# A change to a kernel

A Trainium2 kernel in raw Bass. Each change is traced through the code before it is run; then its result is given, and at the end why.

## The inputs

From the reference program:

~~~python
kernel_name = 'mk_xattn_seq_d1_seqx_r8_c16d22'
~~~

The reference program's inputs, by name, type and shape:

~~~text
x: float32 [128, 64, 128]
ctx_1024: float32 [128, 64, 128]
mask_BxS2_ff1: float32 [128, 64]
L0_xattn_w_q: float32 [128, 1024]
L0_xattn_w_k: float32 [128, 1024]
L0_xattn_w_v: float32 [128, 1024]
L0_xattn_w_r: float32 [128, 1024]
L0_xattn_mlp_w: float32 [1024, 128]
L0_xattn_u1: float32 [1, 16, 1, 64]
L0_xattn_u2: float32 [1, 16, 1, 64]
L0_xattn_R: float32 [128, 128]
L0_xattn_ln_gamma: float32 [128]
L0_xattn_ln_beta: float32 [128]
~~~

## The kernel

This version passes the check below. Parts that the changes do not touch are left out, as marked.

~~~python
from contextlib import ExitStack
import concourse.bass as bass
from concourse import mybir
def xattn_program(nc, x, h, mask, w_q, w_k, w_v, w_r, mlp_w, u1, u2, R, gamma, beta, out):
    F32, F32R = mybir.dt.float32, mybir.dt.float32r
    ALU = mybir.AluOpType
    ACT = mybir.ActivationFunctionType
    AX = mybir.AxisListType
    B, SEG, MODEL = x.shape
    TOT = h.shape[1]
    NH, D = u1.shape
    XR, HR = SEG // NH, TOT // NH
    NB = NH * D // D
    NC = NB // 2
    PAIRS = B // 2
    HP = PAIRS // 2
    GP = 4
    GROUPS = PAIRS // GP
    BANK = 512
    HALF = 64
    SHRINK = 2.0**-40
    EXP_SCALE = -(1.0 / SHRINK) / D**0.5
    EPS = 1e-5
    WIN = TOT + SEG
    LAG_T, LAG_V = 3, 4
    FIRST = 6
    OUT_SLOT = GROUPS + LAG_V
    NORM_SLOT = OUT_SLOT + 1
    TOKENS = [("tokens", k) for k in (1, 2, 0)]
    FOLD = [("fold", k) for k in range(4)]
    POS = [("pos", (k % XR, k // XR)) for k in range(16)]
    VAL = [("val", (k // 2, k % 2)) for k in range(16)]
    KEYS = [[("key", (g, c)) for c in range(NC)] + [("query", (g, c)) for c in range(NC // 2)] for g in range(2)]
    OUT = [("out", 0)]
    POSVAL = sum(([p, v] for p, v in zip(POS, VAL[4:])), []) + POS[12:]
    BLOCK_START = TOKENS + VAL[:3] + FOLD[:2] + VAL[3:4] + FOLD[2:]
    LOAD_SLOT = GROUPS - 2
    def spread(slots, jobs, over):
        for k, job in enumerate(jobs):
            slots[over[k * len(over) // len(jobs)]].append(job)
    def block_slots(n):
        first = 13 if n == -1 else FIRST
        slots = {i: [] for i in range(first, FIRST + GROUPS)}
        if n == -1:
            slots[13] += BLOCK_START + POSVAL + KEYS[0]
        elif n is None:
            spread(slots, BLOCK_START, range(FIRST, FIRST + 2))
            spread(slots, POSVAL, range(FIRST + 2, LOAD_SLOT))
            spread(slots, KEYS[0], range(LOAD_SLOT, GROUPS))
        if n != NH - 1:
            spread(slots, KEYS[1], range(GROUPS, OUT_SLOT))
        if n != -1:
            slots[OUT_SLOT] += OUT
        return slots
    PROLOGUE, BODY, LAST = block_slots(-1), block_slots(None), block_slots(NH - 1)
    ON_ACT = ("tokens", "fold", "val", "key", "query")
    ON_DVE = ("tokens", "fold", "pos", "key", "query", "out")
    def known(n):
        return isinstance(n, int)
    def stage(n, i, lag):
        g = i - lag
        if g < GROUPS:
            return None if known(n) and n < 0 else (n, g)
        return None if known(n) and n == NH - 1 else (n + 1, g - GROUPS)
    def wait_some(engine, semaphore, count):
        if not known(count) or count > 0:
            engine.wait_ge(semaphore, count)
    def count(slots, kinds, end=None):
        return sum(k in kinds for k, _ in sum(slots.values(), [])[:end])
    ALL = ON_ACT + ON_DVE
    PRO_JOBS, BODY_JOBS = count(PROLOGUE, ALL), count(BODY, ALL)
    PRO_ACT, BODY_ACT = count(PROLOGUE, ON_ACT), count(BODY, ON_ACT)
    PRO_DVE, BODY_DVE = count(PROLOGUE, ON_DVE), count(BODY, ON_DVE)
    RING = 4
    assert BODY_JOBS % RING == 0
    PRO_BANK = -PRO_JOBS % RING
    def jobs_before(n):
        return 0 if known(n) and n < 0 else n * BODY_JOBS + PRO_JOBS
    def act_before(n):
        return 0 if known(n) and n < 0 else n * BODY_ACT + PRO_ACT
    def dve_before(n):
        return 0 if known(n) and n < 0 else n * BODY_DVE + PRO_DVE
    def numbered(slots, first_bank=0):
        at, result = 0, {}
        for i, jobs in slots.items():
            result[i] = [(at + k, (first_bank + at + k) % RING, *job) for k, job in enumerate(jobs)]
            at += len(jobs)
        return result
    def block_of(n):
        return {-1: PROLOGUE, NH - 1: LAST}[n] if known(n) else BODY
    def numbered_block(n):
        return numbered(block_of(n), PRO_BANK if known(n) and n < 0 else 0).items()
    with ExitStack() as ctx:
        def sb(name, shape, dt=F32):
            return ctx.enter_context(nc.sbuf_tensor(name, shape, dt))
        def sem(name):
            return ctx.enter_context(nc.semaphore(name))
        wq = sb("wq", [128, NC * 128])
        wqT = sb("wqT", [128, NC, MODEL])
        wk_hi, wk_lo = sb("wk_hi", [128, NC * 128], F32R), sb("wk_lo", [128, NC * 128], F32R)
        wv_hi, wv_lo = sb("wv_hi", [128, NC * 128], F32R), sb("wv_lo", [128, NC * 128], F32R)
        mlp = sb("mlp", [128, NC, MODEL])
        rT = sb("rT", [128, NH * TOT])
        r_diag = sb("r_diag", [128, 2 * TOT])
        fold_hi, fold_lo = sb("fold_hi", [128, NB * TOT + SEG], F32R), sb("fold_lo", [128, NB * TOT + SEG], F32R)
        u2r = sb("u2r", [128, WIN])
# ... lines 107 to 117 left out
        kT = [sb(f"kT{g}", [128, HP * TOT]) for g in range(2)]
# ... lines 119 to 130 left out
        attT = sb("attT", [128, NC, XR, B])
# ... lines 132 to 134 left out
        psum = ctx.enter_context(nc.psum_tensor("psum", [128, 8, BANK], F32))
        score_bank = [psum[:, k, :] for k in range(2)]
        prob_bank = psum[:, 2, :]
        att_bank = psum[:, 3, :]
        job_bank = [psum[:, 4 + k, :] for k in range(RING)]
        pos_dram = nc.dram_tensor("pos_dram", (NH, B, SEG * TOT), F32, kind="Internal").ap()
        val_dram = nc.dram_tensor("val_dram", (NH, B, TOT * D), F32, kind="Internal").ap()
        u2r_dram = nc.dram_tensor("u2r_dram", (1, NH * TOT), F32, kind="Internal").ap()
        wk_raw, wv_raw, wr_raw = (kT[0][:, k * 1024:(k + 1) * 1024] for k in range(3))
        R_tok = kT[0][:, 3072:3200]
        u1_rows, u2_rows = kT[0][0:NH, 3200:3328], kT[0][0:NH, 3328:3456]
        mask_tok = kT[0][:, 3456:3520]
        wr_twice = kT[1][:, 0:2048]
        RT = kT[1][:, 2048:2176]
        u2r_row = kT[1][0:1, 0:NH * TOT]
        setup_loaded = sem("setup_loaded")
        beta_loaded = sem("beta_loaded")
        ident_zero, ident_ready = sem("ident_zero"), sem("ident_ready")
        pool_fills, dve_fills = sem("pool_fills"), sem("dve_fills")
        weights_high, weights_split = sem("weights_high"), sem("weights_split")
        setup_products, setup_copied = sem("setup_products"), sem("setup_copied")
        u2r_stored = sem("u2r_stored")
        x_loaded, h_loaded, u2r_loaded, res_loaded = sem("x_loaded"), sem("h_loaded"), sem("u2r_loaded"), sem("res_loaded")
        diag_ready, u1_ready = sem("diag_ready"), sem("u1_ready")
        job_done, job_act, job_dve = sem("job_done"), sem("job_act"), sem("job_dve")
        pos_stored, val_stored = [sem(f"pos_stored{k}") for k in range(4)], [sem(f"val_stored{k}") for k in range(4)]
        pos_loaded, val_loaded = [sem(f"pos_loaded{k}") for k in range(4)], [sem(f"val_loaded{k}") for k in range(4)]
        scores_done, scores_added, scores_marked = sem("scores_done"), sem("scores_added"), sem("scores_marked")
        least_done, shift_done, exp_done = sem("least_done"), sem("shift_done"), sem("exp_done")
        inverse_done, weight_done, prob_done = sem("inverse_done"), sem("weight_done"), sem("prob_done")
        transposed, probT_done, values_done = sem("transposed"), sem("probT_done"), sem("values_done")
        att_act, att_dve = sem("att_act"), sem("att_dve")
# ... lines 167 to 169 left out
        NORM_STEPS = 6
        SETUP_LOADS = 11
# ... lines 172 to 174 left out
        def rows(array, n, width):
            return array[:, bass.ds(n * width, width)]
        def key_cols(g, half, c, e):
            view = kT[g][HALF * half:HALF * (half + 1), :].rearrange("k (p t c e) -> k p t c e", t=HR, c=NC, e=2)
            return view[:, :, :, c, e].rearrange("k p t -> k t p")
        def query_cols(g, half, cc, f):
            view = q_diag[g][HALF * half:HALF * (half + 1), :].rearrange(
                "k (p z s c q f) -> k p z s c q f", z=2, s=XR, c=NC // 2, q=2, f=2)
            return view[:, :, half, :, cc, :, f].rearrange("k p s q -> k q s p")
        def att_cols(g, half, f):
            b = HALF * half + GP * g
            return attT[HALF * f:HALF * (f + 1), :, :, b:b + GP].rearrange("k a s b -> k b s a")
        def att_from(half, f):
            view = att_bank[HALF * half:HALF * (half + 1), 0:GP * SEG].rearrange("k (b s a f) -> k b s a f", b=GP, s=XR, f=2)
            return view[:, :, :, :, f]
        def window(tile, width, start, step):
            return bass.AP(tile[:, :].tensor, start, [[width, 128], [step, 4], [1, TOT]])
        block = ctx.enter_context(nc.Block())
        @block.sync
        def _(sp):
# ... lines 195 to 200 left out
            for dst, src in loads:
                sp.dma_start(dst, src).then_inc(setup_loaded, 16)
            sp.dma_start(beta_b[:, :], beta.partition_broadcast(128)).then_inc(beta_loaded, 16)
            def load_tokens(n):
                sp.dma_start(x_tok[:, :], rows(x_rows, n, XR * MODEL)).then_inc(x_loaded, 16)
                sp.dma_start(h_tok[:, :], rows(h_rows, n, HR * MODEL)).then_inc(h_loaded, 16)
            def load_u2r(n):
                sp.dma_start(u2r[:, 0:TOT], u2r_dram[0:1, bass.ds(n * TOT, TOT)].partition_broadcast(128)).then_inc(u2r_loaded, 16)
            def store_jobs(n, slots, jobs):
                for at, _, kind, what in jobs:
                    if kind == "pos":
                        s, ag = what
                        k = s + XR * ag
                        sp.wait_ge(job_dve, dve_before(n) + count(slots, ON_DVE, at + 1))
                        dst = pos_dram[bass.ds(n + 1, 1), :, (16 * s + 4 * ag) * TOT:(16 * s + 4 * ag + 4) * TOT]
                        sp.dma_start(dst.rearrange("o b c -> (o b) c"), pos_out[k % 4][:, :]).then_inc(pos_stored[k % 4], 16)
                    if kind == "val":
                        t, vh = what
                        k = 2 * t + vh
                        sp.wait_ge(job_act, act_before(n) + count(slots, ON_ACT, at + 1))
                        dst = val_dram[bass.ds(n + 1, 1), :, k * BANK:(k + 1) * BANK]
                        sp.dma_start(dst.rearrange("o b c -> (o b) c"), val_out[k % 4][:, :]).then_inc(val_stored[k % 4], 16)
# ... lines 223 to 229 left out
            def load_val(n, g):
                wait_some(sp, values_done, n * GROUPS + (g - 3))
                for half in range(2):
                    b = HALF * half + GP * g
                    src = val_dram[bass.ds(n, 1), b:b + GP, :].rearrange("o p (j d) -> (o j) p d", d=D)
                    sp.dma_start(val_in[g % 4][:, half, :, :], src).then_inc(val_loaded[g % 4], 16)
            load_tokens(0)
            sp.wait_ge(setup_copied, 3)
            sp.dma_start(u2r_dram, u2r_row).then_inc(u2r_stored, 16)
            sp.wait_ge(u2r_stored, 16)
            load_u2r(0)
            def block_program(n):
                slots = block_of(n)
                for i, jobs in numbered_block(n):
                    if i == FIRST and slots is not LAST:
                        load_tokens(n + 1)
                        load_u2r(n + 1)
                    if i == FIRST + 4:
                        sp.dma_start(x_res[:, :], rows(x_rows, n, XR * MODEL)).then_inc(res_loaded, 16)
                    if i == LOAD_SLOT and slots is not LAST:
                        for k in range(4):
                            sp.wait_ge(pos_stored[k], (n + 1) * 64 + 64)
                    if stage(n, i, -2):
                        load_pos(*stage(n, i, -2))
                    if i == GROUPS + 1 and slots is not LAST:
                        for k in range(4):
                            sp.wait_ge(val_stored[k], (n + 1) * 64 + 64)
                    if stage(n, i, 1):
                        load_val(*stage(n, i, 1))
                    store_jobs(n, slots, jobs)
# ... lines 260 to 264 left out
        def _(pool):
# ... lines 266 to 268 left out
            nc.gpsimd.affine_select(out=ident[:, :], in_=ident[:, :], compare_op=ALU.not_equal, fill=1.0, base=0,
                                    pattern=[[-1, 128]], channel_multiplier=1).then_inc(ident_ready, 1)
            nc.gpsimd.memset(r_diag[:, :], 0.0).then_inc(pool_fills, 1)
            nc.gpsimd.memset(power[:, :], -0.5).then_inc(pool_fills, 1)
            nc.gpsimd.memset(epsilon[:, :], EPS).then_inc(pool_fills, 1)
            for g in range(2):
                nc.gpsimd.memset(q_diag[g][:, :], 0.0).then_inc(pool_fills, 1)
            def fill_diag(n):
                nc.gpsimd.tensor_copy(r_diag[0:HALF, 0:TOT], rT[0:HALF, bass.ds(n * TOT, TOT)])
                nc.gpsimd.tensor_copy(r_diag[HALF:, TOT:], rT[HALF:, bass.ds(n * TOT, TOT)]).then_inc(diag_ready, 1)
                pool.wait_ge(diag_ready, n + 1)
            def fill_u1(n):
                nc.gpsimd.tensor_copy(u1_head[:, :], u1s[:, bass.ds(n, 1)]).then_inc(u1_ready, 1)
            pool.wait_ge(setup_copied, 2)
            pool.wait_ge(pool_fills, 5)
            pool.wait_ge(pool_dmas, 16)
            fill_diag(0)
            fill_u1(0)
            def probabilities(n, g):
                pool.wait_ge(weight_done, n * GROUPS + (g + 1))
                p = prob[g % 4][:, :].rearrange("k (p j) -> k p j", j=TOT)
                nc.gpsimd.tensor_tensor(p, p, weight[:, g % 4, :].unsqueeze(2).to_broadcast([128, GP, TOT]),
                                        ALU.mult).then_inc(prob_done, 1)
            def layer_norm(n):
                y3 = y[:, :].rearrange("b (s m) -> b s m", m=MODEL)
# ... lines 294 to 304 left out
                step(6, nc.gpsimd.tensor_tensor(y3, y3, beta_b[:, :].unsqueeze(1).to_broadcast([128, XR, MODEL]), ALU.add))
                pool.wait_ge(norm_steps, n * NORM_STEPS + NORM_STEPS)
                nc.gpsimd.dma_start(rows(out_rows, n, XR * MODEL), y[:, :]).then_inc(pool_dmas, 16)
            def block_program(n):
                slots = block_of(n)
                for i in slots:
                    if i == FIRST and slots is not LAST:
                        pool.wait_ge(prob_done, n * GROUPS + (FIRST - 1))
                        fill_diag(n + 1)
                    if i == FIRST + 4 and slots is not LAST:
                        fill_u1(n + 1)
                    if stage(n, i, 1):
                        probabilities(*stage(n, i, 1))
                    if i == NORM_SLOT and slots is not PROLOGUE:
                        layer_norm(n)
# ... lines 320 to 325 left out
        def _(act):
# ... lines 327 to 332 left out
            for half in range(2):
                last = nc.scalar.activation(mask_i[HALF * half:HALF * (half + 1), :],
                                            psum[0:SEG, 2, 160 + HALF * half:160 + HALF * (half + 1)], ACT.Copy)
            last.then_inc(setup_copied, 1)
            act.wait_ge(setup_products, 2)
            for k in range(4):
                dst = rT[:, :].rearrange("k (x b) -> k x b", b=NB)[:, :, 4 * k:4 * k + 4]
                last = nc.scalar.activation(dst, psum[:, 4 + k, :].rearrange("k (b x) -> k x b", b=4), ACT.Copy)
            last.then_inc(setup_copied, 1)
            act.wait_ge(setup_products, 3)
            for k in range(4):
                last = nc.scalar.activation(u2r_row[:, k * BANK:(k + 1) * BANK], psum[0:1, k, :], ACT.Copy, scale=SHRINK)
            last.then_inc(setup_copied, 1)
            def copy_jobs(n, slots, jobs):
                for at, bank, kind, what in jobs:
                    if kind not in ON_ACT:
                        continue
                    ps = job_bank[bank]
                    act.wait_ge(job_done, jobs_before(n) + (at + 1))
                    if kind == "tokens" and what == 0:
                        nc.scalar.activation(xT[:, :], ps, ACT.Copy)
                        last = nc.scalar.activation(xT_hi[:, :], ps, ACT.Copy)
                    if kind == "tokens" and what > 0:
                        last = nc.scalar.activation(hT_hi[:, (what - 1) * BANK:what * BANK], ps, ACT.Copy)
                    if kind == "fold":
                        last = nc.scalar.activation(fold_hi[:, what * BANK:(what + 1) * BANK], ps, ACT.Copy, scale=SHRINK)
                    if kind == "val":
                        k = 2 * what[0] + what[1]
                        if not isinstance(n, int) or n >= 0 or k >= 4:
                            act.wait_ge(val_stored[k % 4], (n + 1) * 64 + 16 * (k // 4))
                        last = nc.scalar.activation(val_out[k % 4][:, :], ps, ACT.Copy)
                    if kind == "key":
                        g, c = what
                        src = ps.rearrange("k (t z p) -> k t z p", t=HR, z=2)
                        for half in range(2):
                            last = nc.scalar.activation(key_cols(g, half, c, 0), src[0:HALF, :, half, :], ACT.Copy)
                    if kind == "query":
                        g, cc = what
                        if isinstance(n, int) and n < 0:
                            act.wait_ge(pool_fills, 5)
                        act.wait_ge(u1_ready, n + 2)
                        src = ps.rearrange("k (q s z p) -> k q s z p", q=2, s=XR, z=2)
                        for half in range(2):
                            last = nc.scalar.activation(query_cols(g, half, cc, 0), src[0:HALF, :, :, half, :], ACT.Identity,
                                                        bias=u1_head[0:HALF, :], scale=SHRINK)
                    last.then_inc(job_act, 1)
            def block_program(n):
                slots = block_of(n)
                for i, jobs in numbered_block(n):
                    if stage(n, i, LAG_T):
                        m, g = stage(n, i, LAG_T)
                        act.wait_ge(transposed, m * GROUPS + (g + 1))
                        wait_some(act, values_done, m * GROUPS + (g - 1))
                        nc.scalar.activation(probT[g % 2][:, :, :], prob_bank.rearrange("j (p i) -> j p i", p=GP),
                                             ACT.Copy).then_inc(probT_done, 1)
                    if stage(n, i, LAG_V):
                        m, g = stage(n, i, LAG_V)
                        act.wait_ge(values_done, m * GROUPS + (g + 1))
                        if i == OUT_SLOT and slots is not PROLOGUE:
                            act.wait_ge(job_done, jobs_before(n) + count(slots, ALL))
                        for f in range(2):
                            last_copy = nc.scalar.activation(att_cols(g, 0, f), att_from(0, f), ACT.Copy)
                        last_copy.then_inc(att_act, 1)
                    copy_jobs(n, slots, jobs)
                    if stage(n, i, 0):
                        m, g = stage(n, i, 0)
                        act.wait_ge(shift_done, m * GROUPS + (g + 1))
                        for p in range(GP):
                            e = prob[g % 4][:, p * TOT:(p + 1) * TOT]
                            last_exp = nc.scalar.activation(e, e, ACT.Exp, bias=shift[:, g % 4, p:p + 1], scale=EXP_SCALE,
                                                            accum_out=total[:, g % 4, p:p + 1])
                        last_exp.then_inc(exp_done, 1)
# ... lines 405 to 409 left out
        def _(dve):
            nc.vector.memset(fold_hi[:, NB * TOT:].bitcast(F32), 0.0).then_inc(dve_fills, 1)
            nc.vector.memset(fold_lo[:, NB * TOT:].bitcast(F32), 0.0).then_inc(dve_fills, 1)
            nc.vector.memset(u2r[:, TOT:], -1.0).then_inc(dve_fills, 1)
            dve.wait_ge(setup_loaded, 16 * SETUP_LOADS)
            nc.vector.tensor_copy(wr_twice.rearrange("m (b z d) -> m b z d", z=2, d=D),
                                  wr_raw.rearrange("m (b d) -> m b d", d=D).unsqueeze(2).to_broadcast([128, NB, 2, D])).then_inc(weights_high, 1)
            nc.vector.tensor_copy(wk_hi[:, :], wk_raw).then_inc(weights_high, 1)
            nc.vector.tensor_copy(wv_hi[:, :], wv_raw).then_inc(weights_high, 1)
            dve.wait_ge(weights_high, 3)
            nc.vector.tensor_tensor(wk_lo[:, :], wk_raw, wk_hi[:, :].bitcast(F32), ALU.subtract)
            nc.vector.tensor_tensor(wv_lo[:, :], wv_raw, wv_hi[:, :].bitcast(F32), ALU.subtract).then_inc(weights_split, 1)
            def copy_jobs(n, slots, jobs):
                for at, bank, kind, what in jobs:
                    if kind not in ON_DVE or kind == "out":
# ... lines 425 to 463 left out
            def output(n, slots):
                (_, bank, _, _), = numbered(slots)[OUT_SLOT]
                dve.wait_ge(job_done, jobs_before(n) + count(slots, ALL))
                dve.wait_ge(res_loaded, n * 16 + 16)
                dve.wait_ge(pool_dmas, n * 16 + 16)
                nc.vector.tensor_tensor(y[:, :], job_bank[bank], x_res[:, :], ALU.add).then_inc(job_dve, 1)
                dve.wait_ge(job_dve, dve_before(n) + count(slots, ON_DVE))
                for s in range(XR):
                    last_stats = nc.vector.bn_stats(stats[:, s, :], y[:, s * MODEL:(s + 1) * MODEL])
                last_stats.then_inc(stats_done, 1)
                dve.wait_ge(dve_fills, 3)
                dve.wait_ge(stats_done, n + 1)
                for s in range(XR):
                    last_aggr = nc.vector.bn_aggr(mean_var[:, s, :], stats[:, s, :])
                last_aggr.then_inc(aggr_done, 1)
# ... lines 479 to 492 left out
            def row_weights(n, g):
                dve.wait_ge(exp_done, n * GROUPS + (g + 1))
                nc.vector.reciprocal(inverse[:, g % 4, :], total[:, g % 4, :]).then_inc(inverse_done, 1)
                dve.wait_ge(inverse_done, n * GROUPS + (g + 1))
                nc.vector.tensor_tensor(weight[:, g % 4, :], inverse[:, g % 4, :], mask_i[:, GP * g:GP * (g + 1)],
                                        ALU.mult).then_inc(weight_done, 1)
            def block_program(n):
                slots = block_of(n)
                for i, jobs in numbered_block(n):
                    if stage(n, i, 0):
                        scores(*stage(n, i, 0))
                    if stage(n, i, 1):
                        row_weights(*stage(n, i, 1))
                    if stage(n, i, LAG_V):
                        m, g = stage(n, i, LAG_V)
                        dve.wait_ge(values_done, m * GROUPS + (g + 1))
                        if i == OUT_SLOT and slots is not PROLOGUE:
                            dve.wait_ge(job_done, jobs_before(n) + count(slots, ALL))
                        for f in range(2):
                            last_copy = nc.vector.tensor_copy(att_cols(g, 1, f), att_from(1, f))
                        last_copy.then_inc(att_dve, 1)
                    copy_jobs(n, slots, jobs)
                    if i == NORM_SLOT and slots is not PROLOGUE:
                        output(n, slots)
# ... lines 517 to 521 left out
        def _(pe):
# ... lines 523 to 532 left out
            nc.tensor.transpose(psum[:, 2, 144:160], u2_rows, ident[0:NH, 0:NH])
            nc.tensor.transpose(psum[0:SEG, 2, 160:288], mask_tok, ident[:, :]).then_inc(setup_products, 1)
            pe.wait_ge(setup_copied, 1)
            pe.wait_ge(weights_high, 1)
            for b in range(NB):
                last = nc.tensor.matmul(psum[:, 4 + b // 4, 128 * (b % 4):128 * (b % 4 + 1)], wr_twice[:, 128 * b:128 * (b + 1)],
                                        RT, start=True, stop=True)
            last.then_inc(setup_products, 1)
            pe.wait_ge(setup_copied, 2)
            for n in range(NH):
                last = nc.tensor.matmul(psum[0:1, n // 4, 128 * (n % 4):128 * (n % 4 + 1)], u2T[0:D, n:n + 1],
                                        rT[0:D, n * TOT:(n + 1) * TOT], start=True, stop=True)
            last.then_inc(setup_products, 1)
            pe.wait_ge(weights_split, 1)
            pe.wait_ge(pool_fills, 5)
            pe.wait_ge(dve_fills, 3)
            x_parts = xT_hi, xT_lo
            h_parts = hT_hi, hT_lo
            def do_jobs(n, slots, jobs):
                order = sum(slots.values(), [])
                for at, bank, kind, what in jobs:
                    ps = job_bank[bank]
                    if at >= RING:
                        pe.wait_ge(job_act, act_before(n) + count(slots, ON_ACT, at - RING + 1)) \
                            if count(slots, ON_ACT, at - RING + 1) else None
                        pe.wait_ge(job_dve, dve_before(n) + count(slots, ON_DVE, at - RING + 1)) \
                            if count(slots, ON_DVE, at - RING + 1) else None
                    def copied(job):
                        end = order.index(job) + 1
                        pe.wait_ge(job_act, act_before(n) + count(slots, ON_ACT, end))
                        pe.wait_ge(job_dve, dve_before(n) + count(slots, ON_DVE, end))
                    if kind == "tokens":
                        src = x_tok if what == 0 else h_tok
                        pe.wait_ge(x_loaded if what == 0 else h_loaded, (n + 1) * 16 + 16)
                        first = 0 if what == 0 else 4 * (what - 1)
                        for k in range(4):
                            last = nc.tensor.transpose(ps[:, 128 * k:128 * (k + 1)], src[:, 128 * (first + k):128 * (first + k + 1)],
                                                       ident[:, :])
                    if kind == "fold":
                        pe.wait_ge(diag_ready, (n + 1) + 1)
                        for q in range(2):
                            last = nc.tensor.matmul(ps[:, 256 * q:256 * (q + 1)], wqT[:, 2 * what + q, :], r_diag[:, :],
                                                    start=True, stop=True)
                    if kind == "pos":
                        s, ag = what
                        if what == (0, 0):
                            copied(FOLD[-1])
                        start = 4 * ag * TOT + SEG - 1 - 16 * s - 4 * ag
                        last = product(ps.rearrange("b (a j) -> b a j", j=TOT),
                                       [part[:, s * B:(s + 1) * B] for part in x_parts],
                                       [window(part, NB * TOT + SEG, start, TOT - 1) for part in (fold_hi, fold_lo)])
                    if kind == "val":
                        t, vh = what
                        if what == (0, 0):
                            copied(("tokens", 2))
                        last = product(ps, [part[:, t * B:(t + 1) * B] for part in h_parts],
                                       [part[:, vh * BANK:(vh + 1) * BANK] for part in (wv_hi, wv_lo)])
                    if kind == "key":
                        g, c = what
                        last = product(ps.rearrange("k (t z p) -> k t z p", t=HR, z=2),
                                       [part[:, c * 128:(c + 1) * 128] for part in (wk_hi, wk_lo)],
                                       [part[:, :].rearrange("m (t z p) -> m t z p", t=HR, z=2)[:, :, :, HP * g:HP * (g + 1)]
                                        for part in h_parts])
                    if kind == "query":
                        g, cc = what
                        for q in range(2):
                            last = nc.tensor.matmul(ps[:, 256 * q:256 * (q + 1)].rearrange("k (s z p) -> k s z p", s=XR, z=2),
                                                    wq[:, (2 * cc + q) * 128:(2 * cc + q + 1) * 128],
                                                    xT[:, :].rearrange("m (s z p) -> m s z p", s=XR, z=2)[:, :, :, HP * g:HP * (g + 1)],
                                                    start=True, stop=True)
                    if kind == "out":
                        pe.wait_ge(att_act, n * GROUPS + GROUPS)
                        pe.wait_ge(att_dve, n * GROUPS + GROUPS)
                        for s in range(XR):
                            for c in range(NC):
                                last = nc.tensor.matmul(ps[:, MODEL * s:MODEL * (s + 1)], attT[:, c, s, :], mlp[:, c, :],
                                                        start=(c == 0), stop=(c == NC - 1))
                    last.then_inc(job_done, 1)
            def block_program(n):
                slots = block_of(n)
                for i, jobs in numbered_block(n):
                    if stage(n, i, 0):
                        m, g = stage(n, i, 0)
                        half = g * GP // HP
                        if i == GROUPS:
                            end = sum(slots.values(), []).index(KEYS[0][-1]) + 1
                            pe.wait_ge(job_act, act_before(n) + count(slots, ON_ACT, end))
                            pe.wait_ge(job_dve, dve_before(n) + count(slots, ON_DVE, end))
                        wait_some(pe, scores_added, m * GROUPS + (g - 1))
                        for k in range(GP):
                            p = GP * g - HP * half + k
                            last_mm = nc.tensor.matmul(score_bank[g % 2][:, k * TOT:(k + 1) * TOT],
                                                       q_diag[half][:, 128 * p:128 * (p + 1)],
                                                       kT[half][:, TOT * p:TOT * (p + 1)], start=True, stop=True)
                        last_mm.then_inc(scores_done, 1)
                    if stage(n, i, LAG_T):
                        m, g = stage(n, i, LAG_T)
                        pe.wait_ge(prob_done, m * GROUPS + (g + 1))
                        wait_some(pe, probT_done, m * GROUPS + g)
                        for k in range(GP):
                            last_mm = nc.tensor.transpose(prob_bank[:, 128 * k:128 * (k + 1)], prob[g % 4][:, TOT * k:TOT * (k + 1)],
                                                          ident[:, :])
                        last_mm.then_inc(transposed, 1)
                    if i == OUT_SLOT and slots is not PROLOGUE:
                        do_jobs(n, slots, jobs)
                    if stage(n, i, LAG_V):
                        m, g = stage(n, i, LAG_V)
                        pe.wait_ge(probT_done, m * GROUPS + (g + 1))
                        pe.wait_ge(val_loaded[g % 4], m * 128 + 32 * (g // 4 + 1))
                        wait_some(pe, att_act, m * GROUPS + g)
                        wait_some(pe, att_dve, m * GROUPS + g)
                        for k in range(GP):
                            for z in range(2):
                                last_mm = nc.tensor.matmul(att_bank[HALF * z:HALF * (z + 1), SEG * k:SEG * (k + 1)],
                                                           val_in[g % 4][:, z, k, :], probT[g % 2][:, k, SEG * z:SEG * (z + 1)],
                                                           start=True, stop=True)
                        last_mm.then_inc(values_done, 1)
                    if i == FIRST:
                        pe.wait_ge(job_act, act_before(n))
                        pe.wait_ge(job_dve, dve_before(n))
                    if i != OUT_SLOT:
                        do_jobs(n, slots, jobs)
            block_program(-1)
            with pe.Fori(0, NH - 1) as n:
                block_program(n)
            block_program(NH - 1)
_NAMES = ["x", "h", "mask", "w_q", "w_k", "w_v", "w_r", "mlp_w", "u1", "u2", "R", "gamma", "beta"]
def kernel(x, ctx_1024, mask_BxS2_ff1, L0_xattn_w_q, L0_xattn_w_k, L0_xattn_w_v, L0_xattn_w_r, L0_xattn_mlp_w,
# ... lines 661 to 672 left out
    for name, a in zip(_NAMES, given):
        a = np.ascontiguousarray(a)
        arrays[f"in_{name}"] = a
        args.append(nc.dram_tensor(f"in_{name}", a.shape, mybir.dt.from_np(a.dtype), kind="ExternalInput").ap())
    args.append(nc.dram_tensor("out", x.shape, mybir.dt.from_np(x.dtype), kind="ExternalOutput").ap())
# ... lines 678 to 681 left out
~~~

## The check

Each version is built for the chip and then run in the instruction-level simulator with its race detector on. The run must end, and the outputs must be finite and agree with the reference within bounds. A version can fail by a data race, a semaphore race, a deadlock, NaN or inf, wrong values, a read of memory that it has not written, or a refusal by the build. The simulator fills memory that was never written with NaN and refuses most reads of bytes that still belong to an earlier tile. The race detector takes semaphore waits and drains, with what follows from them, as order. Queue order serves between TensorE's matmuls and transposes, except in the row-tile case below; on another engine it does not order a compute instruction's write after an earlier compute instruction's read, whatever the distance. It also counts as data races, when nothing orders them, two engines on one PSUM bank and 32-partition quadrant, reads included; two matmuls from different row tiles of one tiling mode into one bank and quadrant; and two Pool instructions in which different Q7 cores both read or both write the same 16 partitions, the cores being counted from each operand's start partition. A wait on an engine's compute instruction covers its earlier compute instructions. Most reads of SBUF or PSUM bytes last written under another tensor's name are refused, padding included.

## Change 1, to the kernel above

~~~diff
--- before.py
+++ after.py
@@ -22,9 +22,9 @@
     EXP_SCALE = -(1.0 / SHRINK) / D**0.5
     EPS = 1e-5
     WIN = TOT + SEG
-    LAG_T, LAG_V = 3, 4
+    LAG_T, LAG_V, LAG_A = 3, 4, 5
     FIRST = 6
-    OUT_SLOT = GROUPS + LAG_V
+    OUT_SLOT = GROUPS - 1 + LAG_A
     NORM_SLOT = OUT_SLOT + 1
     TOKENS = [("tokens", k) for k in (1, 2, 0)]
     FOLD = [("fold", k) for k in range(4)]
@@ -32,8 +32,15 @@
     VAL = [("val", (k // 2, k % 2)) for k in range(16)]
     KEYS = [[("key", (g, c)) for c in range(NC)] + [("query", (g, c)) for c in range(NC // 2)] for g in range(2)]
     OUT = [("out", 0)]
-    POSVAL = sum(([p, v] for p, v in zip(POS, VAL[4:])), []) + POS[12:]
-    BLOCK_START = TOKENS + VAL[:3] + FOLD[:2] + VAL[3:4] + FOLD[2:]
+    BLOCK_START = TOKENS + FOLD[:1]
+    for k in range(1, 4):
+        BLOCK_START += [VAL[k - 1], FOLD[k]]
+    BLOCK_START += VAL[3:5]
+    others = sum(([a, b] for a, b in zip(KEYS[0], VAL[5:])), []) + KEYS[0][11:]
+    REST = []
+    for k, job in enumerate(POS):
+        REST += [job] if k % 5 == 4 else [job, others.pop(0)]
+    REST += others
     LOAD_SLOT = GROUPS - 2
     def spread(slots, jobs, over):
         for k, job in enumerate(jobs):
@@ -42,13 +49,13 @@
         first = 13 if n == -1 else FIRST
         slots = {i: [] for i in range(first, FIRST + GROUPS)}
         if n == -1:
-            slots[13] += BLOCK_START + POSVAL + KEYS[0]
+            slots[13] += BLOCK_START + REST
         elif n is None:
             spread(slots, BLOCK_START, range(FIRST, FIRST + 2))
-            spread(slots, POSVAL, range(FIRST + 2, LOAD_SLOT))
-            spread(slots, KEYS[0], range(LOAD_SLOT, GROUPS))
+            spread(slots, REST, range(FIRST + 2, GROUPS))
         if n != NH - 1:
             spread(slots, KEYS[1], range(GROUPS, OUT_SLOT))
+            assert HP // GP <= FIRST + 2 and all(j[0] != "pos" for i in slots if LOAD_SLOT <= i for j in slots[i])
         if n != -1:
             slots[OUT_SLOT] += OUT
         return slots
@@ -100,7 +107,6 @@
         wk_hi, wk_lo = sb("wk_hi", [128, NC * 128], F32R), sb("wk_lo", [128, NC * 128], F32R)
         wv_hi, wv_lo = sb("wv_hi", [128, NC * 128], F32R), sb("wv_lo", [128, NC * 128], F32R)
         mlp = sb("mlp", [128, NC, MODEL])
-        rT = sb("rT", [128, NH * TOT])
         r_diag = sb("r_diag", [128, 2 * TOT])
         fold_hi, fold_lo = sb("fold_hi", [128, NB * TOT + SEG], F32R), sb("fold_lo", [128, NB * TOT + SEG], F32R)
         u2r = sb("u2r", [128, WIN])
@@ -135,18 +141,19 @@
         psum = ctx.enter_context(nc.psum_tensor("psum", [128, 8, BANK], F32))
         score_bank = [psum[:, k, :] for k in range(2)]
         prob_bank = psum[:, 2, :]
-        att_bank = psum[:, 3, :]
+        att_bank = [psum[:, 3, k * GP * SEG:(k + 1) * GP * SEG] for k in range(2)]
         job_bank = [psum[:, 4 + k, :] for k in range(RING)]
         pos_dram = nc.dram_tensor("pos_dram", (NH, B, SEG * TOT), F32, kind="Internal").ap()
         val_dram = nc.dram_tensor("val_dram", (NH, B, TOT * D), F32, kind="Internal").ap()
+        rT_dram = nc.dram_tensor("rT_dram", (D, NH * TOT), F32, kind="Internal").ap()
         u2r_dram = nc.dram_tensor("u2r_dram", (1, NH * TOT), F32, kind="Internal").ap()
         wk_raw, wv_raw, wr_raw = (kT[0][:, k * 1024:(k + 1) * 1024] for k in range(3))
         R_tok = kT[0][:, 3072:3200]
         u1_rows, u2_rows = kT[0][0:NH, 3200:3328], kT[0][0:NH, 3328:3456]
         mask_tok = kT[0][:, 3456:3520]
-        wr_twice = kT[1][:, 0:2048]
-        RT = kT[1][:, 2048:2176]
-        u2r_row = kT[1][0:1, 0:NH * TOT]
+        RT = kT[0][:, 3520:3648]
+        u2r_row = kT[1][0:1, NH * TOT:2 * NH * TOT]
+        rT = kT[1][0:D, 0:NH * TOT]
         setup_loaded = sem("setup_loaded")
         beta_loaded = sem("beta_loaded")
         ident_zero, ident_ready = sem("ident_zero"), sem("ident_ready")
@@ -155,7 +162,8 @@
         setup_products, setup_copied = sem("setup_products"), sem("setup_copied")
         u2r_stored = sem("u2r_stored")
         x_loaded, h_loaded, u2r_loaded, res_loaded = sem("x_loaded"), sem("h_loaded"), sem("u2r_loaded"), sem("res_loaded")
-        diag_ready, u1_ready = sem("diag_ready"), sem("u1_ready")
+        rT_stored, diag_loaded = sem("rT_stored"), sem("diag_loaded")
+        u1_ready = sem("u1_ready")
         job_done, job_act, job_dve = sem("job_done"), sem("job_act"), sem("job_dve")
         pos_stored, val_stored = [sem(f"pos_stored{k}") for k in range(4)], [sem(f"val_stored{k}") for k in range(4)]
         pos_loaded, val_loaded = [sem(f"pos_loaded{k}") for k in range(4)], [sem(f"val_loaded{k}") for k in range(4)]
@@ -184,8 +192,8 @@
         def att_cols(g, half, f):
             b = HALF * half + GP * g
             return attT[HALF * f:HALF * (f + 1), :, :, b:b + GP].rearrange("k a s b -> k b s a")
-        def att_from(half, f):
-            view = att_bank[HALF * half:HALF * (half + 1), 0:GP * SEG].rearrange("k (b s a f) -> k b s a f", b=GP, s=XR, f=2)
+        def att_from(g, half, f):
+            view = att_bank[g % 2][HALF * half:HALF * (half + 1), :].rearrange("k (b s a f) -> k b s a f", b=GP, s=XR, f=2)
             return view[:, :, :, :, f]
         def window(tile, width, start, step):
             return bass.AP(tile[:, :].tensor, start, [[width, 128], [step, 4], [1, TOT]])
@@ -206,6 +214,10 @@
                 sp.dma_start(h_tok[:, :], rows(h_rows, n, HR * MODEL)).then_inc(h_loaded, 16)
             def load_u2r(n):
                 sp.dma_start(u2r[:, 0:TOT], u2r_dram[0:1, bass.ds(n * TOT, TOT)].partition_broadcast(128)).then_inc(u2r_loaded, 16)
+            def load_diag(n):
+                for half in range(2):
+                    sp.dma_start(r_diag[HALF * half:HALF * (half + 1), TOT * half:TOT * (half + 1)],
+                                 rT_dram[:, bass.ds(n * TOT, TOT)]).then_inc(diag_loaded, 16)
             def store_jobs(n, slots, jobs):
                 for at, _, kind, what in jobs:
                     if kind == "pos":
@@ -234,6 +246,11 @@
                     src = val_dram[bass.ds(n, 1), b:b + GP, :].rearrange("o p (j d) -> (o j) p d", d=D)
                     sp.dma_start(val_in[g % 4][:, half, :, :], src).then_inc(val_loaded[g % 4], 16)
             load_tokens(0)
+            sp.wait_ge(setup_copied, 2)
+            sp.dma_start(rT_dram, rT).then_inc(rT_stored, 16)
+            sp.wait_ge(pool_fills, 5)
+            sp.wait_ge(rT_stored, 16)
+            load_diag(0)
             sp.wait_ge(setup_copied, 3)
             sp.dma_start(u2r_dram, u2r_row).then_inc(u2r_stored, 16)
             sp.wait_ge(u2r_stored, 16)
@@ -243,6 +260,7 @@
                 for i, jobs in numbered_block(n):
                     if i == FIRST and slots is not LAST:
                         load_tokens(n + 1)
+                        load_diag(n + 1)
                         load_u2r(n + 1)
                     if i == FIRST + 4:
                         sp.dma_start(x_res[:, :], rows(x_rows, n, XR * MODEL)).then_inc(res_loaded, 16)
@@ -273,16 +291,11 @@
             nc.gpsimd.memset(epsilon[:, :], EPS).then_inc(pool_fills, 1)
             for g in range(2):
                 nc.gpsimd.memset(q_diag[g][:, :], 0.0).then_inc(pool_fills, 1)
-            def fill_diag(n):
-                nc.gpsimd.tensor_copy(r_diag[0:HALF, 0:TOT], rT[0:HALF, bass.ds(n * TOT, TOT)])
-                nc.gpsimd.tensor_copy(r_diag[HALF:, TOT:], rT[HALF:, bass.ds(n * TOT, TOT)]).then_inc(diag_ready, 1)
-                pool.wait_ge(diag_ready, n + 1)
             def fill_u1(n):
                 nc.gpsimd.tensor_copy(u1_head[:, :], u1s[:, bass.ds(n, 1)]).then_inc(u1_ready, 1)
-            pool.wait_ge(setup_copied, 2)
+            pool.wait_ge(setup_copied, 1)
             pool.wait_ge(pool_fills, 5)
             pool.wait_ge(pool_dmas, 16)
-            fill_diag(0)
             fill_u1(0)
             def probabilities(n, g):
                 pool.wait_ge(weight_done, n * GROUPS + (g + 1))
@@ -308,9 +321,6 @@
             def block_program(n):
                 slots = block_of(n)
                 for i in slots:
-                    if i == FIRST and slots is not LAST:
-                        pool.wait_ge(prob_done, n * GROUPS + (FIRST - 1))
-                        fill_diag(n + 1)
                     if i == FIRST + 4 and slots is not LAST:
                         fill_u1(n + 1)
                     if stage(n, i, 1):
@@ -336,8 +346,8 @@
             last.then_inc(setup_copied, 1)
             act.wait_ge(setup_products, 2)
             for k in range(4):
-                dst = rT[:, :].rearrange("k (x b) -> k x b", b=NB)[:, :, 4 * k:4 * k + 4]
-                last = nc.scalar.activation(dst, psum[:, 4 + k, :].rearrange("k (b x) -> k x b", b=4), ACT.Copy)
+                dst = rT.rearrange("k (x b) -> k x b", b=NB)[:, :, 4 * k:4 * k + 4]
+                last = nc.scalar.activation(dst, psum[0:D, 4 + k, :].rearrange("k (b x) -> k x b", b=4), ACT.Copy)
             last.then_inc(setup_copied, 1)
             act.wait_ge(setup_products, 3)
             for k in range(4):
@@ -385,13 +395,13 @@
                         wait_some(act, values_done, m * GROUPS + (g - 1))
                         nc.scalar.activation(probT[g % 2][:, :, :], prob_bank.rearrange("j (p i) -> j p i", p=GP),
                                              ACT.Copy).then_inc(probT_done, 1)
-                    if stage(n, i, LAG_V):
-                        m, g = stage(n, i, LAG_V)
+                    if stage(n, i, LAG_A):
+                        m, g = stage(n, i, LAG_A)
                         act.wait_ge(values_done, m * GROUPS + (g + 1))
-                        if i == OUT_SLOT and slots is not PROLOGUE:
+                        if i == GROUPS + LAG_A and slots is not PROLOGUE:
                             act.wait_ge(job_done, jobs_before(n) + count(slots, ALL))
                         for f in range(2):
-                            last_copy = nc.scalar.activation(att_cols(g, 0, f), att_from(0, f), ACT.Copy)
+                            last_copy = nc.scalar.activation(att_cols(g, 0, f), att_from(g, 0, f), ACT.Copy)
                         last_copy.then_inc(att_act, 1)
                     copy_jobs(n, slots, jobs)
                     if stage(n, i, 0):
@@ -412,11 +422,9 @@
             nc.vector.memset(fold_lo[:, NB * TOT:].bitcast(F32), 0.0).then_inc(dve_fills, 1)
             nc.vector.memset(u2r[:, TOT:], -1.0).then_inc(dve_fills, 1)
             dve.wait_ge(setup_loaded, 16 * SETUP_LOADS)
-            nc.vector.tensor_copy(wr_twice.rearrange("m (b z d) -> m b z d", z=2, d=D),
-                                  wr_raw.rearrange("m (b d) -> m b d", d=D).unsqueeze(2).to_broadcast([128, NB, 2, D])).then_inc(weights_high, 1)
             nc.vector.tensor_copy(wk_hi[:, :], wk_raw).then_inc(weights_high, 1)
             nc.vector.tensor_copy(wv_hi[:, :], wv_raw).then_inc(weights_high, 1)
-            dve.wait_ge(weights_high, 3)
+            dve.wait_ge(weights_high, 2)
             nc.vector.tensor_tensor(wk_lo[:, :], wk_raw, wk_hi[:, :].bitcast(F32), ALU.subtract)
             nc.vector.tensor_tensor(wv_lo[:, :], wv_raw, wv_hi[:, :].bitcast(F32), ALU.subtract).then_inc(weights_split, 1)
             def copy_jobs(n, slots, jobs):
@@ -503,13 +511,13 @@
                         scores(*stage(n, i, 0))
                     if stage(n, i, 1):
                         row_weights(*stage(n, i, 1))
-                    if stage(n, i, LAG_V):
-                        m, g = stage(n, i, LAG_V)
+                    if stage(n, i, LAG_A):
+                        m, g = stage(n, i, LAG_A)
                         dve.wait_ge(values_done, m * GROUPS + (g + 1))
-                        if i == OUT_SLOT and slots is not PROLOGUE:
+                        if i == GROUPS + LAG_A and slots is not PROLOGUE:
                             dve.wait_ge(job_done, jobs_before(n) + count(slots, ALL))
                         for f in range(2):
-                            last_copy = nc.vector.tensor_copy(att_cols(g, 1, f), att_from(1, f))
+                            last_copy = nc.vector.tensor_copy(att_cols(g, 1, f), att_from(g, 1, f))
                         last_copy.then_inc(att_dve, 1)
                     copy_jobs(n, slots, jobs)
                     if i == NORM_SLOT and slots is not PROLOGUE:
@@ -533,30 +541,32 @@
             nc.tensor.transpose(psum[:, 2, 144:160], u2_rows, ident[0:NH, 0:NH])
             nc.tensor.transpose(psum[0:SEG, 2, 160:288], mask_tok, ident[:, :]).then_inc(setup_products, 1)
             pe.wait_ge(setup_copied, 1)
-            pe.wait_ge(weights_high, 1)
             for b in range(NB):
-                last = nc.tensor.matmul(psum[:, 4 + b // 4, 128 * (b % 4):128 * (b % 4 + 1)], wr_twice[:, 128 * b:128 * (b + 1)],
+                last = nc.tensor.matmul(psum[0:D, 4 + b // 4, 128 * (b % 4):128 * (b % 4 + 1)], wr_raw[:, D * b:D * (b + 1)],
                                         RT, start=True, stop=True)
             last.then_inc(setup_products, 1)
             pe.wait_ge(setup_copied, 2)
             for n in range(NH):
                 last = nc.tensor.matmul(psum[0:1, n // 4, 128 * (n % 4):128 * (n % 4 + 1)], u2T[0:D, n:n + 1],
-                                        rT[0:D, n * TOT:(n + 1) * TOT], start=True, stop=True)
+                                        rT[:, n * TOT:(n + 1) * TOT], start=True, stop=True)
             last.then_inc(setup_products, 1)
             pe.wait_ge(weights_split, 1)
             pe.wait_ge(pool_fills, 5)
             pe.wait_ge(dve_fills, 3)
             x_parts = xT_hi, xT_lo
             h_parts = hT_hi, hT_lo
+            def bank_free(n, slots, at):
+                for semaphore, kinds, before in ((job_act, ON_ACT, act_before(n)), (job_dve, ON_DVE, dve_before(n))):
+                    if at >= RING:
+                        wait_some(pe, semaphore, before + count(slots, kinds, at - RING + 1))
+                    else:
+                        after = count(BODY, kinds) - count(BODY, kinds, BODY_JOBS - RING + at + 1)
+                        wait_some(pe, semaphore, before - after)
             def do_jobs(n, slots, jobs):
                 order = sum(slots.values(), [])
                 for at, bank, kind, what in jobs:
                     ps = job_bank[bank]
-                    if at >= RING:
-                        pe.wait_ge(job_act, act_before(n) + count(slots, ON_ACT, at - RING + 1)) \
-                            if count(slots, ON_ACT, at - RING + 1) else None
-                        pe.wait_ge(job_dve, dve_before(n) + count(slots, ON_DVE, at - RING + 1)) \
-                            if count(slots, ON_DVE, at - RING + 1) else None
+                    bank_free(n, slots, at)
                     def copied(job):
                         end = order.index(job) + 1
                         pe.wait_ge(job_act, act_before(n) + count(slots, ON_ACT, end))
@@ -569,7 +579,7 @@
                             last = nc.tensor.transpose(ps[:, 128 * k:128 * (k + 1)], src[:, 128 * (first + k):128 * (first + k + 1)],
                                                        ident[:, :])
                     if kind == "fold":
-                        pe.wait_ge(diag_ready, (n + 1) + 1)
+                        pe.wait_ge(diag_loaded, (n + 1) * 32 + 32)
                         for q in range(2):
                             last = nc.tensor.matmul(ps[:, 256 * q:256 * (q + 1)], wqT[:, 2 * what + q, :], r_diag[:, :],
                                                     start=True, stop=True)
@@ -600,13 +610,18 @@
                                                     wq[:, (2 * cc + q) * 128:(2 * cc + q + 1) * 128],
                                                     xT[:, :].rearrange("m (s z p) -> m s z p", s=XR, z=2)[:, :, :, HP * g:HP * (g + 1)],
                                                     start=True, stop=True)
-                    if kind == "out":
-                        pe.wait_ge(att_act, n * GROUPS + GROUPS)
-                        pe.wait_ge(att_dve, n * GROUPS + GROUPS)
-                        for s in range(XR):
-                            for c in range(NC):
-                                last = nc.tensor.matmul(ps[:, MODEL * s:MODEL * (s + 1)], attT[:, c, s, :], mlp[:, c, :],
-                                                        start=(c == 0), stop=(c == NC - 1))
+                    last.then_inc(job_done, 1)
+            def output(n, slots, pieces):
+                (at, bank, _, _), = numbered(slots)[OUT_SLOT]
+                if pieces[0] == 0:
+                    bank_free(n, slots, at)
+                    pe.wait_ge(att_act, n * GROUPS + GROUPS)
+                    pe.wait_ge(att_dve, n * GROUPS + GROUPS)
+                for s in pieces:
+                    for c in range(NC):
+                        last = nc.tensor.matmul(job_bank[bank][:, MODEL * s:MODEL * (s + 1)], attT[:, c, s, :], mlp[:, c, :],
+                                                start=(c == 0), stop=(c == NC - 1))
+                if pieces[-1] == XR - 1:
                     last.then_inc(job_done, 1)
             def block_program(n):
                 slots = block_of(n)
@@ -618,6 +633,9 @@
                             end = sum(slots.values(), []).index(KEYS[0][-1]) + 1
                             pe.wait_ge(job_act, act_before(n) + count(slots, ON_ACT, end))
                             pe.wait_ge(job_dve, dve_before(n) + count(slots, ON_DVE, end))
+                        if i == HP // GP:
+                            pe.wait_ge(job_act, act_before(n))
+                            pe.wait_ge(job_dve, dve_before(n))
                         wait_some(pe, scores_added, m * GROUPS + (g - 1))
                         for k in range(GP):
                             p = GP * g - HP * half + k
@@ -633,25 +651,24 @@
                             last_mm = nc.tensor.transpose(prob_bank[:, 128 * k:128 * (k + 1)], prob[g % 4][:, TOT * k:TOT * (k + 1)],
                                                           ident[:, :])
                         last_mm.then_inc(transposed, 1)
-                    if i == OUT_SLOT and slots is not PROLOGUE:
-                        do_jobs(n, slots, jobs)
+                    if i == NORM_SLOT and slots is not PROLOGUE:
+                        output(n, slots, range(2, XR))
                     if stage(n, i, LAG_V):
                         m, g = stage(n, i, LAG_V)
                         pe.wait_ge(probT_done, m * GROUPS + (g + 1))
                         pe.wait_ge(val_loaded[g % 4], m * 128 + 32 * (g // 4 + 1))
-                        wait_some(pe, att_act, m * GROUPS + g)
-                        wait_some(pe, att_dve, m * GROUPS + g)
+                        wait_some(pe, att_act, m * GROUPS + (g - 1))
+                        wait_some(pe, att_dve, m * GROUPS + (g - 1))
                         for k in range(GP):
                             for z in range(2):
-                                last_mm = nc.tensor.matmul(att_bank[HALF * z:HALF * (z + 1), SEG * k:SEG * (k + 1)],
+                                last_mm = nc.tensor.matmul(att_bank[g % 2][HALF * z:HALF * (z + 1), SEG * k:SEG * (k + 1)],
                                                            val_in[g % 4][:, z, k, :], probT[g % 2][:, k, SEG * z:SEG * (z + 1)],
                                                            start=True, stop=True)
                         last_mm.then_inc(values_done, 1)
-                    if i == FIRST:
-                        pe.wait_ge(job_act, act_before(n))
-                        pe.wait_ge(job_dve, dve_before(n))
                     if i != OUT_SLOT:
                         do_jobs(n, slots, jobs)
+                    elif slots is not PROLOGUE:
+                        output(n, slots, range(2))
             block_program(-1)
             with pe.Fori(0, NH - 1) as n:
                 block_program(n)
~~~

### Trace

1. Hunks in order.
 - Constants: LAG_A = 5 is added and OUT_SLOT becomes GROUPS - 1 + LAG_A. BLOCK_START and REST replace the old job orders, and an assert is added.
 - rT loses its own SBUF tensor and becomes a view of kT[1]. RT, u2r_row and wr_raw use move, wr_twice goes, and rT_dram is new.
 - att_bank becomes two 256-column halves of PSUM bank 3.
 - Semaphores rT_stored and diag_loaded replace diag_ready. SP gains load_diag; Pool loses fill_diag and its prob_done wait.
 - ACT and DVE copy att at LAG_A. weights_high now counts to 2.
 - PE: wr_raw matmuls write psum[0:D, 4..7]. bank_free is new, output is split over OUT_SLOT and NORM_SLOT, the block-start wait moves to i == HP // GP, and the att waits drop by one group.

2. Sizes. mask_tok is 64 wide, so SEG = 64; u1 has 16 rows transposed and D = HALF = 64. TOT = 128, B = 128, MODEL = 128, so PAIRS = 64, HP = 32, GROUPS = 16, XR = 4, HR = 8, NC = 8. OUT_SLOT = 16 - 1 + 5 = 20, the old 16 + 4. NORM_SLOT = 21, as before.

3. Do the job lists keep their counts? BLOCK_START is 3 + 1 + 6 + 2 = 12 (TOKENS, four FOLD, VAL 0..4). `others` is 22 + 1 = 23, and POS consumes 13 of them (k = 4, 9, 14 skip), so REST is 16 + 23 = 39. With KEYS[1] (12) and OUT (1) the body has 64 jobs, divisible by RING. The last POS sits at index 27 of REST: 27*8//39 = 5, slot 13, below LOAD_SLOT = 14. HP // GP = 8 <= 8. Both halves of the assert hold, in the prologue too, whose POS jobs are all in slot 13.

4. Are KEYS[0] jobs too early now? They start in slot 8. Scores for half 0 use groups 0..7 in PE slots 0..7, so PE has issued them before the key matmuls, and ACT and DVE overwrite kT[0] only after job_done. The first query of KEYS[0] is others[16], REST index 32, slot 14; fill_u1 runs in Pool slot 10, and `act.wait_ge(u1_ready, n + 2)` guards it.

5. Does rT in kT[1] survive long enough? ACT writes rT (partitions 0..63, columns 0..2047) and then setup_copied reaches 2. SP waits for 2, stores, waits rT_stored 16 and only then loads r_diag. u2r_row is columns 2048..4095 of partition 0, disjoint. KEYS[1] in the prologue comes after fold jobs, which wait `diag_loaded, (n + 1) * 32 + 32`, hence after the store. The zeros of r_diag come from Pool under pool_fills 5, which SP awaits. Both loads of one block are counted in full: 32 for block -1. load_diag(n + 1) at slot 6 overwrites r_diag; SP has earlier waited on job_dve for POS jobs, and those follow the folds of the previous block. RT in kT[0] is 3520..3647, past mask_tok's end at 3520. The writer of RT is in left-out lines.

6. bank_free for at < 4. For a body block at = 0: the last three body jobs are query, query, out, so DVE subtracts 3 and ACT 2. The bank's last user is job 60, a query, covered by both. After the prologue (no out) DVE still covers the fourth-last job and ACT one more. For n = -1 the counts are negative and skipped. The removed block-start wait at slot 6 reappears at slot 8, ahead of the first scores that read half 1. That is early enough.

7. Output split. PE in slot 20 issues values of the next group 0, then pieces 0 and 1 after waiting att_act and att_dve for n*16 + 16; ACT copies group 15 in its slot 20, needing only values_done from PE slot 19. Pieces 2 and 3 come in slot 21 before values there, and then job_done rises. ACT's and DVE's group-0 copies into attT wait for it at i = 21. No cycle appears.

8. Now the att bank. PE writes `att_bank[g % 2]`, with `wait_some(pe, att_act, m * GROUPS + (g - 1))`. The halves are `psum[:, 3, k * GP * SEG:(k + 1) * GP * SEG]`: 256 fp32 columns each, both in bank 3. Each 2 KiB bank is 512 fp32, so the two buffers are one bank. Values writes partitions 0..63 (z = 0) and 64..127 (z = 1), that is all four quadrants. ACT reads quadrants 0 and 1, DVE 2 and 3.

9. Is values(g) ordered against the read of group g - 1? First trip, prologue: PE slot 20 issues values(0); slot 21 issues values(1). ACT slot 21 copies att group 0 after `act.wait_ge(values_done, 1)`; the extra job_done wait is skipped since slots is PROLOGUE. For values(1) PE waits probT_done >= 2, which ACT raises in slot 20, before its group-0 att copy. The att_act and att_dve counts are 0 + (1 - 1) = 0, skipped. val_loaded comes from SP, whose load does not depend on att. The transposes in PE slot 21 wait prob_done 3 and probT_done 2, neither following the copy.

10. Does ACT or DVE wait for values(1) before reading? ACT's probT copy of slot 21 (group 2) waits transposed 3, raised by PE before values(1), and values_done >= 1. The att copy wants values_done >= 1. DVE: `dve.wait_ge(values_done, m * GROUPS + (g + 1))` is also 1. The rest of DVE's slot is in printed block order; scores for a later group depends on scores_done, which PE issues at the start of a slot, before values. So nothing makes values(1) complete before the reads, nor the reads before values(1).

11. A middle trip, m = 3, g = 6 at i = 10: PE values(6) waits att_act >= 53, groups up to 4 of that block. ACT and DVE copy group 5 in slot 10 once values_done >= 54. The last_copy of group 5 would be att_act 54, awaited only by values(7). Group 5's read and group 6's write touch different columns of bank 3 in the same quadrants, unordered. The pattern repeats on every trip. Before the change the wait was m * GROUPS + g, which held the write until the read of g - 1 was finished.

12. Do disjoint columns save it? The Trainium skill's PSUM page says that a different address in the same bank and quadrant still collides, between a TensorE write and a ScalarE or VectorE read, and the rule is to guard by bank and quadrant. The check counts exactly that as a data race. The columns keep the bytes apart but not the accesses. ACT against DVE is separate quadrants and is fine.

13. Remaining place: the setup matmuls write psum[0:D, 4 + b // 4] and ACT reads psum[0:D] after setup_products 2; M is 64, operands wr_raw [128, 64] and RT [128, 128], legal. DVE's wait of weights_high >= 2 matches its two increments.

14. Weighing. The only fault found is the halved bank 3: PE writing values(g) while ScalarE and VectorE read group g - 1, first at values(1) in the prologue. No semaphore wait orders the pair on any schedule, so it does not depend on timing. No deadlock or build refusal was found in the printed lines ahead of it. The forecast is a PSUM bank conflict reported as a data race.

Verdict before the run: it fails with a data race (chance of passing: 5 in 100).

### Result

The version failed with a data race.

~~~text
PsumBankConflict: PSUM bank conflict (core 0): Activation READ(psum) and the earlier PE WRITE(psum) both use PSUM bank 3, partitions 0-31, and nothing orders them: the earlier instruction is PE instruction #275 and engine Activation is only synchronized with PE instructions through #268.
Prior Instruction I-3286 :  PE Matmult out=[dt.float32@psum_set+1984:[[4096, 64], [1, 64]]] in=[dt.float32@probT1_set+384:[[512, 128], [1, 64]], dt.float32@val_in1_set+192:[[512, 128], [1, 64]]] start_tensor_calc=True stop_tensor_calc=True tile_size=(128, 64) tile_position=(0, 0) 
Current Instruction I-1142 : ACT Activation wait:S[values_done]>=1 out=[dt.float32@attT_set:[[4096, 64], [1, 4], [128, 4], [512, 8]]] in=[dt.float32@psum_set+1536:[[4096, 64], [2, 128]], 0, 1, 0] func=ActivationFunctionType.Copy 
~~~

## Trying a fix

Steps 8 to 11 found this fault. PE #275 writes columns 448..511 of bank 3, partitions 0-63, in `values(1)`; Activation copies group 0 from column 0 after `values_done` >= 1, synchronized only through #268. The groups need separate quadrants, with one reader for each.

~~~diff
--- before.py
+++ after.py
@@ -142,5 +142,5 @@
         score_bank = [psum[:, k, :] for k in range(2)]
         prob_bank = psum[:, 2, :]
-        att_bank = [psum[:, 3, k * GP * SEG:(k + 1) * GP * SEG] for k in range(2)]
+        att_bank = [psum[HALF * k:HALF * (k + 1), 3, :] for k in range(2)]
         job_bank = [psum[:, 4 + k, :] for k in range(RING)]
         pos_dram = nc.dram_tensor("pos_dram", (NH, B, SEG * TOT), F32, kind="Internal").ap()
@@ -194,5 +194,6 @@
             return attT[HALF * f:HALF * (f + 1), :, :, b:b + GP].rearrange("k a s b -> k b s a")
         def att_from(g, half, f):
-            view = att_bank[g % 2][HALF * half:HALF * (half + 1), :].rearrange("k (b s a f) -> k b s a f", b=GP, s=XR, f=2)
+            cols = att_bank[g % 2][:, GP * SEG * half:GP * SEG * (half + 1)]
+            view = cols.rearrange("k (b s a f) -> k b s a f", b=GP, s=XR, f=2)
             return view[:, :, :, :, f]
         def window(tile, width, start, step):
@@ -396,11 +397,12 @@
                         nc.scalar.activation(probT[g % 2][:, :, :], prob_bank.rearrange("j (p i) -> j p i", p=GP),
                                              ACT.Copy).then_inc(probT_done, 1)
-                    if stage(n, i, LAG_A):
+                    if stage(n, i, LAG_A) and stage(n, i, LAG_A)[1] % 2 == 0:
                         m, g = stage(n, i, LAG_A)
                         act.wait_ge(values_done, m * GROUPS + (g + 1))
                         if i == GROUPS + LAG_A and slots is not PROLOGUE:
                             act.wait_ge(job_done, jobs_before(n) + count(slots, ALL))
-                        for f in range(2):
-                            last_copy = nc.scalar.activation(att_cols(g, 0, f), att_from(g, 0, f), ACT.Copy)
+                        for half in range(2):
+                            for f in range(2):
+                                last_copy = nc.scalar.activation(att_cols(g, half, f), att_from(g, half, f), ACT.Copy)
                         last_copy.then_inc(att_act, 1)
                     copy_jobs(n, slots, jobs)
@@ -512,11 +514,10 @@
                     if stage(n, i, 1):
                         row_weights(*stage(n, i, 1))
-                    if stage(n, i, LAG_A):
+                    if stage(n, i, LAG_A) and stage(n, i, LAG_A)[1] % 2 == 1:
                         m, g = stage(n, i, LAG_A)
                         dve.wait_ge(values_done, m * GROUPS + (g + 1))
-                        if i == GROUPS + LAG_A and slots is not PROLOGUE:
-                            dve.wait_ge(job_done, jobs_before(n) + count(slots, ALL))
-                        for f in range(2):
-                            last_copy = nc.vector.tensor_copy(att_cols(g, 1, f), att_from(g, 1, f))
+                        for half in range(2):
+                            for f in range(2):
+                                last_copy = nc.vector.tensor_copy(att_cols(g, half, f), att_from(g, half, f))
                         last_copy.then_inc(att_dve, 1)
                     copy_jobs(n, slots, jobs)
@@ -616,6 +617,6 @@
                 if pieces[0] == 0:
                     bank_free(n, slots, at)
-                    pe.wait_ge(att_act, n * GROUPS + GROUPS)
-                    pe.wait_ge(att_dve, n * GROUPS + GROUPS)
+                    pe.wait_ge(att_act, n * (GROUPS // 2) + GROUPS // 2)
+                    pe.wait_ge(att_dve, n * (GROUPS // 2) + GROUPS // 2)
                 for s in pieces:
                     for c in range(NC):
@@ -658,9 +659,9 @@
                         pe.wait_ge(probT_done, m * GROUPS + (g + 1))
                         pe.wait_ge(val_loaded[g % 4], m * 128 + 32 * (g // 4 + 1))
-                        wait_some(pe, att_act, m * GROUPS + (g - 1))
-                        wait_some(pe, att_dve, m * GROUPS + (g - 1))
+                        wait_some(pe, (att_act, att_dve)[g % 2], m * (GROUPS // 2) + g // 2)
                         for k in range(GP):
                             for z in range(2):
-                                last_mm = nc.tensor.matmul(att_bank[g % 2][HALF * z:HALF * (z + 1), SEG * k:SEG * (k + 1)],
+                                at = GP * SEG * z + SEG * k
+                                last_mm = nc.tensor.matmul(att_bank[g % 2][:, at:at + SEG],
                                                            val_in[g % 4][:, z, k, :], probT[g % 2][:, k, SEG * z:SEG * (z + 1)],
                                                            start=True, stop=True)
~~~

Even groups occupy quadrants 0 and 1, read by ACT; odd groups occupy 2 and 3, read by DVE. Before `values(g)`, PE waits for group g - 2 on its reader, so adjacent groups may overlap. Each semaphore gains eight per block, matching the output waits. DVE's group 1 follows the `job_done` wait in `output`. The main risks are left-out lines that count `att_act` or `att_dve`, and a second fault in the reordered jobs. Chance of passing: 82 in 100.

The patched version passed the check.

The pass confirms that quadrants split by group, with one reader each, leave no conflict. "need separate quadrants" is too strong: separate banks, or order, would also serve. This cures the fault and keeps the double buffer. It gives up the split of one group's copy between ACT and DVE. The waits on g - 2 are all that reuse needs. No hunk was tested alone, and the patched version was not run on a chip.

## Why change 1 failed

The deciding rule, stated by the message and by the Trainium skill's PSUM page, is that two engines collide by bank and quadrant, not by address. Before the change PE's waits on `att_act` and `att_dve` at `m * GROUPS + g` kept each write behind the preceding group's copies.

On a chip, the skill page says an overlapping pair raises `PSUM_COLLISION` and readers mostly get wrong data. Whether these two meet in time is not run.

The trace in hindsight. Steps 8 to 12 decided it.

Two slips, neither bearing on the cause. Step 4, "groups 0..7 in PE slots 0..7": slots run from 6 to 21, so groups 0 to 5 are scored in slots 16 to 21 of the block before, and only 6 and 7 in slots 6 and 7. Step 6, "the counts are negative": for at = 3 both are 0, and ACT's is 0 for at = 2 as well; they are still skipped.

Step 5 leaves RT's writer to left-out lines, and step 10 leaves DVE's `scores` and part of its `copy_jobs` to them. The failing result settles the doubt of step 10 for ACT; the DVE read is not named by the message. The patched version passed, so nothing left out there hid a second fault that the check could find.

To carry over. When a PSUM buffer is doubled and a wait is loosened by one generation, check that the two halves lie in different banks or quadrants, or that other waits still order their accesses. Disjoint columns within one bank and quadrant do not separate the accesses of two engines, reads included.
